# A change to a kernel

A Trainium2 kernel in raw Bass. Each change is traced through the code before it is run; then its result is given, and at the end why.

## The inputs

From the reference program:

~~~python
kernel_name = 'mk_adaln_ffn_d2_seqx_r4_42fb34'
~~~

The reference program's inputs, by name, type and shape:

~~~text
x: float32 [4, 512, 512]
fside_BxSxS_0: float32 [4, 512, 512]
cond_512: float32 [4, 128]
L0_cond_w: float32 [512]
L0_cond_u: float32 [512]
L0_ffn_W: float32 [512, 512]
L0_ffn_gate_w: float32 [8, 512]
L0_ffn_A: float32 [8, 16, 512]
L0_ffn_B: float32 [8, 512, 16]
L1_cond_w: float32 [512]
L1_cond_u: float32 [512]
L1_ffn_router_w: float32 [512, 8]
L1_ffn_Wa: float32 [8, 512, 128]
L1_ffn_Wb: float32 [8, 128, 512]
~~~

## The kernel

This version passes the check below. Parts that the changes do not touch are left out, as marked.

~~~python
from contextlib import ExitStack
from math import log
import concourse.bass as bass
from concourse import mybir
F32 = mybir.dt.float32
F32R = mybir.dt.float32r
U32 = mybir.dt.uint32
ALU = mybir.AluOpType
ACT = mybir.ActivationFunctionType
AX = mybir.AxisListType
P = 128
B, T, C = 4, 512, 512
CT = C // P
TT = T // P
NE = 8
RANK0 = 16
ALPHA = 16.0
# ... lines 18 to 23 left out
SMALL = 10
def build(nc, xT, kT, cond, wu_dram, w_ffn0, gate0, lora_a, lora_b, router1, wa1, wb1, out,
          comb_dram):
    with ExitStack() as ctx:
        def sb(name, shape, dt=F32):
            return ctx.enter_context(nc.sbuf_tensor(name, shape, dt))
        def sem(name):
            return ctx.enter_context(nc.semaphore(name))
        x_sb = sb("x_sb", [P, B * CT * T])
        k_sb = sb("k_sb", [P, CT, T])
        cond0 = sb("cond0", [P, CT, T])
        cond1 = sb("cond1", [P, CT, T])
        cond1_hi = sb("cond1_hi", [P, CT, T], F32R)
        cond1_lo = sb("cond1_lo", [P, CT, T], F32R)
        wffn = sb("wffn", [P, CT, C])
        wgate = sb("wgate", [P, CT, NE])
        wrouter = sb("wrouter", [P, CT, NE])
        wlora_a = sb("wlora_a", [P, CT, P])
        wlora_b = sb("wlora_b", [P, C])
        wa_hi = sb("wa_hi", [P, NE, CT, P], F32R)
        wa_lo = sb("wa_lo", [P, NE, CT, P], F32R)
        wb_hi = sb("wb_hi", [P, NE, C], F32R)
        wb_lo = sb("wb_lo", [P, NE, C], F32R)
        eu = sb("eu", [P, CT, T])
        fd = sb("fd", [P, CT, T])
# ... lines 49 to 54 stand in the diff
        hs = sb("hs", [P, 2, T])
        hs_hi = sb("hs_hi", [P, 2, T], F32R)
        hs_lo = sb("hs_lo", [P, 2, T], F32R)
        ident = sb("ident", [P, P])
        ones = sb("ones", [P, 2])
        iota = sb("iota", [P, TT, 2, NE])
# ... lines 61 to 68 stand in the diff
        ln_gain = sb("ln_gain", [P, B])
        lntiny = sb("lntiny", [P, 2])
        lg = sb("lg", [P, TT, NE])
        mx_ready = sb("mx_ready", [P, 1])
        mx = sb("mx", [P, TT, 8])
# ... lines 74 to 83 left out
        acc = ctx.enter_context(nc.psum_tensor("acc", [P, 4, T], F32))
        hb = ctx.enter_context(nc.psum_tensor("hb", [P, 3, T], F32))
        mis = ctx.enter_context(nc.psum_tensor("mis", [P, T], F32))
        lgp = [mis[:, 0:32].rearrange("p (t e) -> p t e", t=TT), mis[:, 32:64].rearrange("p (t e) -> p t e", t=TT)]
        ssp = mis[:, 64:64 + TT]
        stage = x_sb[:, 2 * CT * T:4 * CT * T]
        cond_bc = comb[:, 0, :]
        x_in, c_in, wu_in, wf_in, wg_in = sem("x_in"), sem("c_in"), sem("wu_in"), sem("wf_in"), sem("wg_in")
        raw_in = sem("raw_in")
# ... lines 93 to 103 stand in the diff
        lorah_done, cond0_used, wrep_done, wrep_evac, lorah_used = sem("lorah_done"), sem("cond0_used"), sem("wrep_done"), sem("wrep_evac"), sem("lorah_used")
        ffn0_done, acc_read, ct_done, ct_evac = sem("ffn0_done"), sem("acc_read"), sem("ct_done"), sem("ct_evac")
        h_done, hs_done, hi_done, lo_done, exp_out_done = (sem(n) for n in ("h_done", "hs_done", "hi_done", "lo_done", "exp_out_done"))
        ffn1_done = sem("ffn1_done")
# ... lines 108 to 144 stand in the diff
            sp.dma_start(wu[:], wu_dram).then_inc(wu_in, 16)
            for ct in range(CT):
                sp.dma_start(k_sb[:, ct, :], kT[0, ct]).then_inc(k_in[ct], 16)
            sp.dma_start(x_sb[:, 0:CT * T], xT[0]).then_inc(x_in, 16)
            sp.dma_start(wgate[:], gate0).then_inc(wf_in, 16)
            sp.dma_start(wlora_a[:], lora_a).then_inc(wf_in, 16)
            sp.dma_start(wffn[:], w_ffn0).then_inc(wf_in, 16)
            sp.dma_start(wlora_b[:], lora_b).then_inc(wf_in, 16)
            sp.dma_start(wrouter[:], router1).then_inc(wf_in, 16)
# ... lines 154 to 202 stand in the diff
        def _(dve):
            V = nc.vector
            dve.wait_ge(c_in, 16)
            V.tensor_reduce(tf[:], cond_bc.rearrange("p (b d) -> p b d", b=B), AX.X, ALU.add).then_inc(setup_v, 1)
            V.memset(lntiny[:, 0:1], LN_TINY).then_inc(setup_v, 1)
# ... lines 208 to 219 left out
            dve.wait_ge(setup_v, 11)
            V.tensor_scalar(om[:], dec[:], -1.0, 1.0, ALU.mult, ALU.add).then_inc(setup_v, 1)
            dve.wait_ge(setup_v, 12)
            V.scalar_tensor_tensor(omd2[:], dec[:], 1.0, om[:], ALU.add, ALU.mult).then_inc(decay_done, 1)
            dve.wait_ge(decay_done, 1)
# ... lines 225 to 231 stand in the diff
            def forward(tile):
                b, l, ct = tile
                d = col(dec, b, l, ct).broadcast_to([P, T])
                dve.wait_ge(ekv_done, s_of(b, l, ct) + 1)
                for f in (fd, fn):
                    V.tensor_tensor_scan(f[:, ct, :], d, f[:, ct, :], 0.0, ALU.mult, ALU.add).then_inc(fwd_done, 1)
            def backward(tile):
# ... lines 239 to 246 left out
                dve.wait_ge(exp_done, s * 2 + 2)
                V.tensor_tensor(fd[:, ct, :], fd[:, ct, :], eu[:, ct, :], ALU.add).then_inc(den_done, 1)
            def ratio(tile):
                b, l, ct = tile
# ... lines 251 to 285 stand in the diff
                    dve.wait_ge(lnss_done, b + 1)
                    V.tensor_scalar(rn[:], rn[:], log(NORM_MIN ** 2 * SS_SCALE), None, ALU.max).then_inc(ssmax_done, 1)
                    dve.wait_ge(rn_done, b + 1)
                    V.tensor_tensor(lg[:], lgp[1], rn[:].unsqueeze(2).broadcast_to([P, TT, NE]), ALU.mult).then_inc(small, 1)
                sync_to(1)
                V.memset(mx_ready[:], 0.0)
                for t in range(TT):
                    last = V.max(mx[:, t, :], lg[:, t, :])
                last.then_inc(small, 1)
                sync_to(2)
                V.tensor_tensor(dlt[:], mx[:, :, 1], mx[:, :, 0], ALU.subtract).then_inc(small, 1)
                for t in range(TT):
                    last = V.max_index(mi[:, t, :], mx[:, t, :], lg[:, t, :])
                last.then_inc(small, 1)
                sync_to(4)
                V.tensor_copy(idxf[:], mi[:, :, 0:2]).then_inc(small, 1)
                dve.wait_ge(edl_done, z + 1)
                V.tensor_scalar(den2[:], edl[:], 1.0, None, ALU.add).then_inc(small, 1)
                sync_to(5)
                dve.wait_ge(consts_done, 3 + NE)
                V.tensor_tensor(oh[:], iota[:], idxf[:].unsqueeze(3).broadcast_to([P, TT, 2, NE]), ALU.is_equal).then_inc(small, 1)
                sync_to(6)
                V.reciprocal(rec2[:], den2[:]).then_inc(small, 1)
                sync_to(8)
                gain = ALPHA if l == 0 else 1.0
                V.tensor_scalar(wp[:, :, 0], rec2[:], gain, None, ALU.mult)
                V.scalar_tensor_tensor(wp[:, :, 1], edl[:], gain, rec2[:], ALU.mult, ALU.mult).then_inc(small, 1)
                sync_to(9)
                V.tensor_tensor(oh[:], oh[:], wp[:].unsqueeze(3).broadcast_to([P, TT, 2, NE]), ALU.mult).then_inc(small, 1)
                sync_to(10)
                if l == 0:
                    wide = (oh[:, :, j, :].unsqueeze(3).broadcast_to([P, TT, NE, RANK0]) for j in range(2))
                    V.tensor_tensor(lora_h[:].rearrange("p (t e r) -> p t e r", t=TT, e=NE), *wide, ALU.add).then_inc(cw_done, 1)
                else:
                    V.tensor_tensor(cw[:], oh[:, :, 0, :], oh[:, :, 1, :], ALU.add).then_inc(cw_done, 1)
            def weigh_lora(b):
                dve.wait_ge(lorah_done, b * 4 + 4)
                dve.wait_ge(wrep_evac, b + 1)
                V.tensor_tensor(lora_h[:], hb[:, 0, :], lora_h[:], ALU.mult).then_inc(lorah_used, 1)
            def residual0(b):
                for o in range(CT):
                    dve.wait_ge(ffn0_done, b * 4 + (o + 1))
                    V.tensor_tensor(x_tile(b, o), acc[:, o, :], x_tile(b, o), ALU.add).then_inc(acc_read, 1)
# ... lines 329 to 381 stand in the diff
            nc.scalar.preload_act_table_set("natural_log_exp_and_others")
            act.wait_ge(wu_in, 16)
            A(wu[:, 0], wu[:, 0], ACT.Exp).then_inc(setup_a, 1)
            act.wait_ge(setup_a, 1)
            A(wu[:, 0], wu[:, 0], ACT.Exp, scale=-1.0).then_inc(setup_a, 1)
            act.wait_ge(setup_v, 1)
            A(tf[:], tf[:], ACT.Exp, scale=-1.0).then_inc(setup_a, 1)
            def exps(tile):
                b, l, ct = tile
# ... lines 391 to 409 stand in the diff
                A(fd[:, ct, :], fd[:, ct, :], ACT.Ln, bias=lntiny[:, 0:1]).then_inc(lnd_done, 1)
            def inverse_den(tile):
                b, l, ct = tile
                act.wait_ge(lnd_done, s_of(b, l, ct) + 1)
                A(fd[:, ct, :], fd[:, ct, :], ACT.Exp, scale=-1.0).then_inc(y_done, 1)
            def sigmoid(tile, step):
                b, l, ct = tile
                s, buf = s_of(b, l, ct), sig[:, ct % 2, :]
                if step == 0:
                    act.wait_ge(xc_done, s + 1)
                    A(buf, buf, ACT.Exp, scale=-1.0).then_inc(sig_exp, 1)
                elif step == 1:
                    act.wait_ge(sig_exp, s + 1)
# ... lines 423 to 431 stand in the diff
                if with_sig:
                    sigmoid(tiles[n - 1], 0)
                if 0 <= n < len(tiles):
                    scale(tiles[n])
                if with_sig:
                    sigmoid(tiles[n - 1], 1)
                if 0 <= n - 1 < len(tiles):
                    log_den(tiles[n - 1])
                if with_sig:
                    sigmoid(tiles[n - 1], 2)
                if 0 <= n - 1 < len(tiles):
                    inverse_den(tiles[n - 1])
            def edl_step(b, l):
# ... lines 445 to 460 stand in the diff
                A(rn[:], ssp, ACT.Ln, scale=SS_SCALE, bias=lntiny[:, 0:1]).then_inc(lnss_done, 1)
                act.wait_ge(ssmax_done, b + 1)
                A(rn[:], rn[:], ACT.Exp, scale=-0.5, bias=lntiny[:, 1:2]).then_inc(rn_done, 1)
                edl_step(b, 1)
            def evac_combT(f):
                act.wait_ge(ct_done, f + 1)
                A(combT, hb[0:NE, 1, :], ACT.Copy).then_inc(ct_evac, 1)
            def weights_hi(which, c):
                act.wait_ge(raw_in, 16 * (which + 1))
                hi = (wa_hi[:].rearrange("p e k r -> p (e k r)"), wb_hi[:].rearrange("p e o -> p (e o)"))[which]
                A(hi[:, c * 1024:(c + 1) * 1024], stage[:, c * 1024:(c + 1) * 1024], ACT.Copy).then_inc(whi_done, 1)
            act.wait_ge(setup_v, 7)
# ... lines 473 to 516 stand in the diff
            G.memset(ident[:], 0.0).then_inc(consts_done, 1)
            pool.wait_ge(consts_done, 1)
            G.affine_select(out=ident[:], in_=ident[:], compare_op=ALU.not_equal, fill=1.0, base=0,
                            pattern=[[-1, P]], channel_multiplier=1).then_inc(consts_done, 1)
            G.memset(ones[:], 1.0).then_inc(consts_done, 1)
            for e in range(NE):
# ... lines 523 to 529 stand in the diff
                s = s_of(b, l, ct)
                pool.wait_ge(den_done, s + 1)
                G.tensor_tensor(eu[:, ct, :], eu[:, ct, :], k_sb[:, ct, :], ALU.mult).then_inc(g_done, 1)
# ... lines 533 to 543 stand in the diff
            def lo_part(f, e):
                n = f * 8 + e
# ... lines 546 to 563 stand in the diff
                how = ("p e k r -> p (e k r)", "p e o -> p (e o)")[which]
                part = slice(c * 1024, (c + 1) * 1024)
                last = G.tensor_tensor(lo[:].rearrange(how)[:, part], stage[:, part],
# ... lines 567 to 644 stand in the diff
            def hidden(f, e):
                if e == 2:
                    pe.wait_ge(ct_evac, f + 1)
                n = 0
                for k in range(CT):
                    for w, c in ((wa_hi, cond1_hi), (wa_hi, cond1_lo), (wa_lo, cond1_hi)):
                        mm = MM(hb[:, (e + 2) % 3, :], w[:, e, k, :], c[:, k, :], start=n == 0, stop=n == 3 * CT - 1)
                        n += 1
                mm.then_inc(h_done, 1)
            def expert_out(f, e):
# ... lines 655 to 661 stand in the diff
                    if e == NE - 1:
# ... lines 663 to 695 stand in the diff
    "wa1": (P, NE * CT * P), "wb1": (P, NE * C),
# ... lines 697 to 730 left out
~~~

## The check

Each version is built for the chip and then run in the instruction-level simulator with its race detector on. The run must end, and the outputs must be finite and agree with the reference within bounds. A version can fail by a data race, a semaphore race, a deadlock, NaN or inf, wrong values, a read of memory that it has not written, or a refusal by the build. The simulator fills memory that was never written with NaN and refuses most reads of bytes that still belong to an earlier tile.

## Change 1, to the kernel above

~~~diff
--- before.py
+++ after.py
@@ -49,6 +49,7 @@
         fn = sb("fn", [P, CT, T])
         sig = sb("sig", [P, 2, T])
         lora_h = sb("lora_h", [P, T])
+        sq = sb("sq", [P, T])
         ss = sb("ss", [P, T])
         combT = ss[0:NE, :]
         comb = sb("comb", [P, 4, T])
@@ -61,8 +62,6 @@
         wu = sb("wu", [P, 2, 2, CT])
         dec = sb("dec", [P, B * 2 * CT])
         omd2 = sb("omd2", [P, B * 2 * CT])
-        omd2_now = sb("omd2_now", [P, 2 * CT])
-        gain_now = sb("gain_now", [P, 2])
         om = sb("om", [P, B * 2 * CT])
         tf = sb("tf", [P, B])
         half = sb("half", [P, B])
@@ -93,11 +92,12 @@
         k_in = [sem(f"k_in{i}") for i in range(CT)]
         comb_in = [sem(f"comb_in{i}") for i in range(4)]
         comb_out, y_out = sem("comb_out"), sem("y_out")
-        consts_done, setup_v, setup_a, decay_done, now_done = (sem(n) for n in ("consts_done", "setup_v", "setup_a", "decay_done", "now_done"))
+        consts_done, setup_v, setup_a, decay_done = (sem(n) for n in ("consts_done", "setup_v", "setup_a", "decay_done"))
         kc_done, fwd_done, bwd_done, den_done, ratio_done = (sem(n) for n in ("kc_done", "fwd_done", "bwd_done", "den_done", "ratio_done"))
         exp_done, scaled_done, lnd_done, y_done = (sem(n) for n in ("exp_done", "scaled_done", "lnd_done", "y_done"))
         ekv_done, g_done, num_done = sem("ekv_done"), sem("g_done"), sem("num_done")
-        xc_done, sig_exp, sig_ln, sig_done, cond_done = (sem(n) for n in ("xc_done", "sig_exp", "sig_ln", "sig_done", "cond_done"))
+        xc_done, sig_exp, sig_ln, sig_done = (sem(n) for n in ("xc_done", "sig_exp", "sig_ln", "sig_done"))
+        cond_done = [sem("cond0_done"), sem("cond1_done")]
         sq_steps, ss_done = sem("sq_steps"), sem("ss_done")
         logits_done, small, edl_done, cw_done = sem("logits_done"), sem("small"), sem("edl_done"), sem("cw_done")
         lnss_done, ssmax_done, rn_done = sem("lnss_done"), sem("ssmax_done"), sem("rn_done")
@@ -108,37 +108,23 @@
         c1hi_done, c1lo_done = sem("c1hi_done"), sem("c1lo_done")
         whi_done, wlo_done = sem("whi_done"), sem("wlo_done")
         block = ctx.enter_context(nc.Block())
-        def isint(b, n):
-            return isinstance(b, int) and b == n
-        def isfirst(b):
-            return isint(b, 0)
+        GROUPS = [(0, 0), (1, 0), (0, 1), (2, 0), (1, 1), (3, 0), (2, 1), (3, 1)]
         def group(b, l):
-            if l == 0:
-                return 0 if isint(b, 0) else b * 2 - 1
-            return 2 * B - 1 if isint(b, B - 1) else b * 2 + 2
+            return GROUPS.index((b, l))
         def s_of(b, l, ct):
             return group(b, l) * CT + ct
+        ACC = [(0, 0), (1, 0), (0, 1), (2, 0), (1, 1), (3, 0), (2, 1), (3, 1)]
+        def acc_count(b, l, o):
+            return ACC.index((b, l)) * CT + o + 1
+        def acc_before(b, l, o):
+            return acc_count(b, l, o) - CT
         def x_tile(b, ct):
-            if isinstance(b, int):
-                return x_sb[:, (b * CT + ct) * T:(b * CT + ct + 1) * T]
-            return x_sb[:, bass.ds(b * (CT * T) + ct * T, T)]
+            return x_sb[:, (b * CT + ct) * T:(b * CT + ct + 1) * T]
         def col(t, b, l, ct):
-            if isinstance(b, int):
-                i = b * 8 + l * 4 + ct
-                return t[:, i:i + 1]
-            return t[:, bass.ds(b * 8 + (l * 4 + ct), 1)]
-        def x1_count(b, o):
-            return o + 1 if isfirst(b) else b * 8 + (o - 3)
-        def y_count(f, o):
-            return 8 * f + o + 5 if isint(f, B - 1) else f * 8 + (o + 9)
-        def tiles_of(b, first, last):
-            groups = ([(0, 0)] if first else []) + ([] if last else [(b + 1, 0)]) + [(b, 1)]
-            return [(bb, l, ct) for bb, l in groups for ct in range(CT)], CT * (len(groups) - 1)
-        def turns(eng, turn):
-            turn(0, True, False)
-            with eng.Fori(1, B - 1) as b:
-                turn(b, False, False)
-            turn(B - 1, False, True)
+            return t[:, b * 8 + l * 4 + ct:b * 8 + l * 4 + ct + 1]
+        def tiles_of(b):
+            groups = [[(0, 0), (1, 0), (0, 1)], [(2, 0), (1, 1)], [(3, 0), (2, 1)], [(3, 1)]][b]
+            return [(bb, l, ct) for bb, l in groups for ct in range(CT)]
         @block.sync
         def _(sp):
             sp.dma_start(cond_bc, cond.partition_broadcast(P)).then_inc(c_in, 16)
@@ -154,49 +140,53 @@
             sp.wait_ge(x_in, 16)
             sp.dma_start(x_sb[:, CT * T:2 * CT * T], xT[1]).then_inc(x_in, 16)
             sp.dma_start(stage, wa1).then_inc(raw_in, 16)
-            def k_load(b, l, cts=range(CT)):
+            def k_load(b, l, *cts):
                 for ct in cts:
                     sp.wait_ge(g_done, s_of(b, l, ct) - 3)
-                    src = kT[b, ct] if isinstance(b, int) else kT[bass.ds(b, 1), ct].rearrange("a p t -> (a p) t")
-                    sp.dma_start(k_sb[:, ct, :], src).then_inc(k_in[ct], 16)
-            def turn(b, first, last):
-                if not last:
-                    k_load(b + 1, 0)
-                k_load(b, 1, (0, 1))
-                if first:
-                    sp.wait_ge(wlo_done, 1)
-                    sp.dma_start(stage, wb1).then_inc(raw_in, 16)
-                k_load(b, 1, (2, 3))
-                if first:
-                    sp.wait_ge(wlo_done, 2)
-                    for n in (2, 3):
-                        sp.wait_ge(x_in, 16 * n)
-                        sp.dma_start(x_sb[:, n * CT * T:(n + 1) * CT * T], xT[n]).then_inc(x_in, 16)
-                else:
-                    comb_store(b - 1)
-                    comb_loads(b - 1, 0)
-                    comb_loads(b - 1, 4)
-                    store(b - 1)
+                    sp.dma_start(k_sb[:, ct, :], kT[b, ct]).then_inc(k_in[ct], 16)
             def comb_store(f):
                 sp.wait_ge(ct_evac, f + 1)
                 sp.dma_start(comb_dram, combT).then_inc(comb_out, 16)
                 sp.wait_ge(comb_out, f * 16 + 16)
-            def comb_loads(f, e0):
-                for e in range(e0, e0 + 4):
+            def comb_load(f, *experts):
+                for e in experts:
                     if e >= 4:
-                        sp.wait_ge(hs_done, f * 8 + (e - 3))
-                    else:
-                        sp.wait_ge(acc_read, f * 8 + 4)
+                        sp.wait_ge(hs_done, f * 8 + e - 3)
+                    elif f > 0:
+                        sp.wait_ge(acc_read, acc_count(f - 1, 1, 0))
                     sp.dma_start(comb[:, e % 4, :], comb_dram[e, :].partition_broadcast(P)).then_inc(comb_in[e % 4], 16)
             def store(f):
                 for o in range(CT):
-                    sp.wait_ge(acc_read, y_count(f, o))
-                    dst = out[f, :, o, :] if isinstance(f, int) else out[bass.ds(f, 1), :, o, :].rearrange("a p t -> (a p) t")
-                    sp.dma_start(dst, x_tile(f, o)).then_inc(y_out, 16)
-            turns(sp, turn)
+                    sp.wait_ge(acc_read, acc_count(f, 1, o))
+                    sp.dma_start(out[f, :, o, :], x_tile(f, o)).then_inc(y_out, 16)
+            k_load(1, 0, 0, 1, 2, 3)
+            k_load(0, 1, 0, 1)
+            sp.wait_ge(wlo_done, 1)
+            sp.dma_start(stage, wb1).then_inc(raw_in, 16)
+            k_load(0, 1, 2, 3)
+            sp.wait_ge(wlo_done, 2)
+            for n in (2, 3):
+                sp.wait_ge(x_in, 16 * n)
+                sp.dma_start(x_sb[:, n * CT * T:(n + 1) * CT * T], xT[n]).then_inc(x_in, 16)
+            for b in range(1, B):
+                if b + 1 < B:
+                    k_load(b + 1, 0, 0, 1, 2, 3)
+                else:
+                    k_load(b, 1, 0, 1, 2, 3)
+                comb_store(b - 1)
+                comb_load(b - 1, 0, 1, 2, 3)
+                if b + 1 < B:
+                    k_load(b, 1, 0, 1)
+                    comb_load(b - 1, 4)
+                    k_load(b, 1, 2)
+                    comb_load(b - 1, 5)
+                    k_load(b, 1, 3)
+                    comb_load(b - 1, 6, 7)
+                else:
+                    comb_load(b - 1, 4, 5, 6, 7)
+                store(b - 1)
             comb_store(B - 1)
-            comb_loads(B - 1, 0)
-            comb_loads(B - 1, 4)
+            comb_load(B - 1, *range(NE))
             store(B - 1)
             sp.wait_ge(y_out, 16 * B * CT)
         @block.vector
@@ -225,7 +215,7 @@
             def cut(tile):
                 b, l, ct = tile
                 dve.wait_ge(k_in[ct], group(b, l) * 16 + 16)
-                if not (isfirst(b) and l == 0):
+                if (b, l) != (0, 0):
                     dve.wait_ge(ratio_done, s_of(b, l, ct) - 3)
                 V.tensor_scalar(fd[:, ct, :], k_sb[:, ct, :], CLAMP, None, ALU.min).then_inc(kc_done, 1)
                 V.tensor_scalar(eu[:, ct, :], k_sb[:, ct, :], wu[:, 1, l, ct:ct + 1], CLAMP, ALU.add, ALU.min).then_inc(kc_done, 1)
@@ -251,35 +241,33 @@
                 s = s_of(b, l, ct)
                 dve.wait_ge(y_done, s + 1)
                 dve.wait_ge(num_done, s + 1)
-                if l == 1 and not isfirst(b):
-                    dve.wait_ge(c1lo_done, b * 4 + (ct - 3))
-                    dve.wait_ge(logits_done, b * 2 + 1)
+                if l == 1 and b > 0:
+                    dve.wait_ge(c1lo_done, b * 4 + ct - 3)
+                    dve.wait_ge(logits_done, group(b - 1, 1) + 1)
                 dst = cond1[:, ct, :] if l else fn[:, ct, :]
                 V.scalar_tensor_tensor(dst, fd[:, ct, :], 1.0 / DEN_MIN, fn[:, ct, :], ALU.min, ALU.mult).then_inc(ratio_done, 1)
-            def cut_x(b, l, ct):
+            def cut_x(tile):
+                b, l, ct = tile
                 if l == 0:
                     dve.wait_ge(x_in, b * 16 + 16)
                 else:
-                    dve.wait_ge(acc_read, x1_count(b, ct))
-                if not (isfirst(b) and l == 0 and ct < 2):
-                    dve.wait_ge(cond_done, s_of(b, l, ct) - 1)
+                    dve.wait_ge(acc_read, acc_count(b, 0, ct))
+                s = s_of(b, l, ct)
+                if s >= 2:
+                    pb, pl = GROUPS[(s - 2) // CT]
+                    dve.wait_ge(cond_done[pl], pb * CT + (s - 2) % CT + 1)
                 V.tensor_scalar(sig[:, ct % 2, :], x_tile(b, ct), X_MIN, None, ALU.max).then_inc(xc_done, 1)
-            def condition(b, l, ct):
-                s, r2 = s_of(b, l, ct), ct % 2
+            def condition1(b, ct):
+                s = s_of(b, 1, ct)
                 dve.wait_ge(sig_done, s + 1)
                 dve.wait_ge(ratio_done, s + 1)
-                if l == 0:
-                    if not isfirst(b):
-                        dve.wait_ge(cond0_used, b * 4 + (ct - 3))
-                    V.tensor_tensor(cond0[:, ct, :], fn[:, ct, :], sig[:, r2, :], ALU.mult).then_inc(cond_done, 1)
-                else:
-                    V.tensor_tensor(cond1[:, ct, :], cond1[:, ct, :], sig[:, r2, :], ALU.mult).then_inc(cond_done, 1)
+                V.tensor_tensor(cond1[:, ct, :], cond1[:, ct, :], sig[:, ct % 2, :], ALU.mult).then_inc(cond_done[1], 1)
             def top2(b, l):
                 z = group(b, l)
                 n0 = z * SMALL
                 def sync_to(n):
                     dve.wait_ge(small, n0 + n)
-                dve.wait_ge(logits_done, b * 2 + 1 if l == 0 else z + 1)
+                dve.wait_ge(logits_done, z + 1)
                 if l == 0:
                     V.tensor_copy(lg[:], lgp[0]).then_inc(small, 1)
                 else:
@@ -329,53 +317,86 @@
             def weigh(f, e):
                 n = f * 8 + e
                 dve.wait_ge(h_done, n + 1)
-                dve.wait_ge(comb_in[e % 4], f * 32 + (e // 4 * 16 + 16))
+                dve.wait_ge(comb_in[e % 4], f * 32 + e // 4 * 16 + 16)
                 if e >= 2:
                     dve.wait_ge(lo_done, n - 1)
-                else:
-                    dve.wait_ge(acc_read, f * 8 + 4)
+                elif f > 0:
+                    dve.wait_ge(acc_read, acc_count(f - 1, 1, 0))
                 V.tensor_tensor(hs[:, e % 2, :], hb[:, (e + 2) % 3, :], comb[:, e % 4, :], ALU.mult).then_inc(hs_done, 1)
             def residual1(f):
                 for o in range(CT):
                     dve.wait_ge(ffn1_done, f * 4 + (o + 1))
                     V.tensor_tensor(x_tile(f, o), acc[:, o, :], x_tile(f, o), ALU.add).then_inc(acc_read, 1)
-            def tick(n, tiles):
+            def tick(n, b):
+                tiles = tiles_of(b)
                 if 0 <= n + 1 < len(tiles):
                     cut(tiles[n + 1])
-                if 0 <= n - 1 < len(tiles):
-                    cut_x(*tiles[n - 1])
                 if 0 <= n < len(tiles):
                     forward(tiles[n])
                 if 0 <= n - 1 < len(tiles):
+                    cut_x(tiles[n - 1])
                     backward(tiles[n - 1])
                 if 0 <= n - 2 < len(tiles):
                     ratio(tiles[n - 2])
-                    condition(*tiles[n - 2])
-            def turn(b, first, last):
-                tiles, m = tiles_of(b, first, last)
-                for n in range(-1, m):
-                    tick(n, tiles)
-                top2(b, 0)
-                if not first:
-                    top2(b - 1, 1)
-                weigh_lora(b)
-                residual0(b)
-                tick(m, tiles)
-                if not first:
-                    weigh(b - 1, 0)
-                for n in range(1, CT + 2):
-                    if not first:
-                        weigh(b - 1, n)
-                    tick(m + n, tiles)
-                if not first:
-                    weigh(b - 1, 6)
-                    weigh(b - 1, 7)
-                    residual1(b - 1)
-            turns(dve, turn)
-            top2(B - 1, 1)
+                    if tiles[n - 2][1] == 1:
+                        condition1(tiles[n - 2][0], tiles[n - 2][2])
+            for n in range(-1, 6):
+                tick(n, 0)
+            top2(0, 0)
+            tick(6, 0)
+            weigh_lora(0)
+            tick(7, 0)
+            residual0(0)
+            for n in range(8, 12):
+                tick(n, 0)
+            top2(1, 0)
+            tick(12, 0)
+            weigh_lora(1)
+            tick(13, 0)
+            residual0(1)
+            top2(0, 1)
+            for n in range(-1, 2):
+                tick(n, 1)
+            weigh(0, 0)
+            weigh(0, 1)
+            for n in range(2, 8):
+                tick(n, 1)
+                weigh(0, n)
+            tick(8, 1)
+            residual1(0)
+            tick(9, 1)
+            tick(-1, 2)
+            tick(0, 2)
+            top2(2, 0)
+            tick(1, 2)
+            top2(1, 1)
+            weigh_lora(2)
+            tick(2, 2)
+            residual0(2)
+            weigh(1, 0)
+            weigh(1, 1)
+            for n in range(2, 8):
+                tick(n + 1, 2)
+                weigh(1, n)
+            tick(9, 2)
+            residual1(1)
+            tick(-1, 3)
+            tick(0, 3)
+            top2(3, 0)
+            top2(2, 1)
+            weigh_lora(3)
+            residual0(3)
+            weigh(2, 0)
+            weigh(2, 1)
+            for n in range(1, 6):
+                tick(n, 3)
+                weigh(2, n + 1)
+            weigh(2, 7)
+            residual1(2)
+            top2(3, 1)
             for e in range(NE):
-                weigh(B - 1, e)
-            residual1(B - 1)
+                weigh(3, e)
+            residual1(3)
         @block.scalar
         def _(act):
             A = nc.scalar.activation
@@ -391,19 +412,11 @@
                 for n, buf in enumerate((fd, eu)):
                     act.wait_ge(kc_done, s_of(b, l, ct) * 2 + (n + 1))
                     A(buf[:, ct, :], buf[:, ct, :], ACT.Exp).then_inc(exp_done, 1)
-            def scale_of(b, l, ct):
-                if isinstance(b, int):
-                    return col(omd2, b, l, ct)
-                return omd2_now[:, (1 - l) * CT + ct:(1 - l) * CT + ct + 1]
-            def fetch_now(b):
-                A(omd2_now[:], omd2[:, bass.ds(b * 8 + CT, 2 * CT)], ACT.Copy).then_inc(now_done, 1)
-                A(gain_now[:], ln_gain[:, bass.ds(b, 2)], ACT.Copy).then_inc(now_done, 1)
-                act.wait_ge(now_done, b * 2)
             def scale(tile):
                 b, l, ct = tile
                 for n, f in enumerate((fd, fn)):
                     act.wait_ge(fwd_done, s_of(b, l, ct) * 2 + (n + 1))
-                    A(f[:, ct, 0:T - 1], f[:, ct, 0:T - 1], ACT.Copy, scale=scale_of(b, l, ct)).then_inc(scaled_done, 1)
+                    A(f[:, ct, 0:T - 1], f[:, ct, 0:T - 1], ACT.Copy, scale=col(omd2, b, l, ct)).then_inc(scaled_done, 1)
             def log_den(tile):
                 b, l, ct = tile
                 act.wait_ge(den_done, s_of(b, l, ct) + 1)
@@ -423,9 +436,9 @@
                     A(buf, buf, ACT.Ln, bias=1.0).then_inc(sig_ln, 1)
                 else:
                     act.wait_ge(sig_ln, s + 1)
-                    gain = ln_gain[:, b:b + 1] if isinstance(b, int) else gain_now[:, 1 - l:2 - l]
-                    A(buf, buf, ACT.Exp, scale=-1.0, bias=gain).then_inc(sig_done, 1)
-            def tick(n, tiles):
+                    A(buf, buf, ACT.Exp, scale=-1.0, bias=ln_gain[:, b:b + 1]).then_inc(sig_done, 1)
+            def tick(n, b):
+                tiles = tiles_of(b)
                 if 0 <= n + 1 < len(tiles):
                     exps(tiles[n + 1])
                 with_sig = 0 <= n - 1 < len(tiles)
@@ -445,16 +458,17 @@
                 act.wait_ge(small, group(b, l) * SMALL + 3)
                 A(edl[:], dlt[:], ACT.Exp).then_inc(edl_done, 1)
             def split_hi(f, ct):
-                act.wait_ge(acc_read, f * 8 + 4)
-                act.wait_ge(cond_done, s_of(f, 1, ct) + 1)
+                if f > 0:
+                    act.wait_ge(h_done, f * 8)
+                act.wait_ge(cond_done[1], f * 4 + ct + 1)
                 A(cond1_hi[:, ct, :], cond1[:, ct, :], ACT.Copy).then_inc(c1hi_done, 1)
             def hi_part(f, e):
                 n = f * 8 + e
                 act.wait_ge(hs_done, n + 1)
                 if e >= 2:
-                    act.wait_ge(exp_out_done, f * 7 + (e - 1))
-                else:
-                    act.wait_ge(acc_read, f * 8 + 4)
+                    act.wait_ge(exp_out_done, f * 7 + e - 1)
+                elif f > 0:
+                    act.wait_ge(acc_read, acc_count(f - 1, 1, 0))
                 A(hs_hi[:, e % 2, :], hs[:, e % 2, :], ACT.Copy).then_inc(hi_done, 1)
             def gates1(b):
                 act.wait_ge(logits_done, group(b, 1) + 1)
@@ -473,44 +487,74 @@
             A(ln_gain[:], ln_gain[:], ACT.Ln).then_inc(setup_a, 1)
             act.wait_ge(setup_a, 4)
             act.wait_ge(decay_done, 1)
-            def turn(b, first, last):
-                tiles, m = tiles_of(b, first, last)
-                if not first and not last:
-                    fetch_now(b)
-                tick(-1, tiles)
-                if not first:
-                    for ct in range(CT):
-                        split_hi(b - 1, ct)
-                for n in range(m):
-                    tick(n, tiles)
-                    if first and 2 <= n < 6:
-                        weights_hi(0, n - 2)
-                edl_step(b, 0)
-                if not first:
-                    gates1(b - 1)
+            def wrep_to_sbuf(b):
                 act.wait_ge(wrep_done, b + 1)
                 A(lora_h[:], hb[:, 1, :], ACT.Copy).then_inc(wrep_evac, 1)
-                if not first:
-                    evac_combT(b - 1)
-                tick(m, tiles)
-                if not first:
-                    hi_part(b - 1, 0)
-                for n in range(1, CT + 2):
-                    if not first:
-                        hi_part(b - 1, n)
-                    tick(m + n, tiles)
-                    if first and n < 5:
-                        weights_hi(1, n - 1)
-                if not first:
-                    hi_part(b - 1, 6)
-                    hi_part(b - 1, 7)
-            turns(act, turn)
+            for n in range(-1, 6):
+                tick(n, 0)
+                if n >= 2:
+                    weights_hi(0, n - 2)
+            edl_step(0, 0)
+            tick(6, 0)
+            wrep_to_sbuf(0)
+            tick(7, 0)
+            for n in range(8, 12):
+                tick(n, 0)
+                weights_hi(1, n - 8)
+            edl_step(1, 0)
+            tick(12, 0)
+            wrep_to_sbuf(1)
+            tick(13, 0)
             for ct in range(CT):
-                split_hi(B - 1, ct)
-            gates1(B - 1)
-            evac_combT(B - 1)
+                split_hi(0, ct)
+            gates1(0)
+            tick(-1, 1)
+            evac_combT(0)
+            tick(0, 1)
+            tick(1, 1)
+            hi_part(0, 0)
+            hi_part(0, 1)
+            for n in range(2, 8):
+                tick(n, 1)
+                hi_part(0, n)
+            tick(8, 1)
+            tick(9, 1)
+            tick(-1, 2)
+            for ct in range(CT):
+                split_hi(1, ct)
+            tick(0, 2)
+            edl_step(2, 0)
+            tick(1, 2)
+            gates1(1)
+            wrep_to_sbuf(2)
+            tick(2, 2)
+            evac_combT(1)
+            hi_part(1, 0)
+            hi_part(1, 1)
+            for n in range(2, 8):
+                tick(n + 1, 2)
+                hi_part(1, n)
+            tick(9, 2)
+            tick(-1, 3)
+            for ct in range(CT):
+                split_hi(2, ct)
+            tick(0, 3)
+            edl_step(3, 0)
+            gates1(2)
+            wrep_to_sbuf(3)
+            evac_combT(2)
+            hi_part(2, 0)
+            hi_part(2, 1)
+            for n in range(1, 6):
+                tick(n, 3)
+                hi_part(2, n + 1)
+            hi_part(2, 7)
+            for ct in range(CT):
+                split_hi(3, ct)
+            gates1(3)
+            evac_combT(3)
             for e in range(NE):
-                hi_part(B - 1, e)
+                hi_part(3, e)
         @block.gpsimd
         def _(pool):
             G = nc.gpsimd
@@ -523,7 +567,11 @@
                 G.memset(iota[:, :, :, e:e + 1], float(e)).then_inc(consts_done, 1)
             def ekv_step(tile):
                 b, l, ct = tile
-                pool.wait_ge(exp_done, s_of(b, l, ct) * 2 + 1)
+                s = s_of(b, l, ct)
+                if s >= CT:
+                    pb, pl = GROUPS[s // CT - 1]
+                    pool.wait_ge(cond_done[pl], pb * CT + ct + 1)
+                pool.wait_ge(exp_done, s * 2 + 1)
                 G.tensor_tensor(fn[:, ct, :], fd[:, ct, :], k_sb[:, ct, :], ALU.mult).then_inc(ekv_done, 1)
             def numerator(tile):
                 b, l, ct = tile
@@ -533,11 +581,21 @@
                 pool.wait_ge(g_done, s + 1)
                 pool.wait_ge(bwd_done, s * 2 + 2)
                 G.tensor_tensor(fn[:, ct, :], fn[:, ct, :], eu[:, ct, :], ALU.add).then_inc(num_done, 1)
-            def tick(n, tiles):
+            def condition0(b, ct):
+                s = s_of(b, 0, ct)
+                pool.wait_ge(sig_done, s + 1)
+                pool.wait_ge(ratio_done, s + 1)
+                if b > 0:
+                    pool.wait_ge(cond0_used, b * 4 + ct - 3)
+                G.tensor_tensor(cond0[:, ct, :], fn[:, ct, :], sig[:, ct % 2, :], ALU.mult).then_inc(cond_done[0], 1)
+            def tick(n, b):
+                tiles = tiles_of(b)
                 if 0 <= n + 1 < len(tiles):
                     ekv_step(tiles[n + 1])
                 if 0 <= n - 1 < len(tiles):
                     numerator(tiles[n - 1])
+                if 0 <= n - 2 < len(tiles) and tiles[n - 2][1] == 0:
+                    condition0(tiles[n - 2][0], tiles[n - 2][2])
             def split_lo(f, ct):
                 pool.wait_ge(c1hi_done, f * 4 + (ct + 1))
                 G.tensor_tensor(cond1_lo[:, ct, :], cond1[:, ct, :], cond1_hi[:, ct, :].bitcast(F32), ALU.subtract).then_inc(c1lo_done, 1)
@@ -546,18 +604,18 @@
                 pool.wait_ge(hi_done, n + 1)
                 G.tensor_tensor(hs_lo[:, e % 2, :], hs[:, e % 2, :], hs_hi[:, e % 2, :].bitcast(F32), ALU.subtract).then_inc(lo_done, 1)
             def squares(b, ct):
-                pool.wait_ge(cond_done, s_of(b, 1, ct) + 1)
+                pool.wait_ge(cond_done[1], b * 4 + ct + 1)
                 n0 = b * 6
                 if ct == 0:
-                    if not isfirst(b):
+                    if b > 0:
                         pool.wait_ge(comb_out, b * 16)
                     G.tensor_tensor(ss[:], cond1[:, 0, :], cond1[:, 0, :], ALU.mult).then_inc(sq_steps, 1)
                     return
                 if ct > 1:
                     pool.wait_ge(sq_steps, n0 + (2 * ct - 1))
-                G.tensor_tensor(lora_h[:], cond1[:, ct, :], cond1[:, ct, :], ALU.mult).then_inc(sq_steps, 1)
+                G.tensor_tensor(sq[:], cond1[:, ct, :], cond1[:, ct, :], ALU.mult).then_inc(sq_steps, 1)
                 pool.wait_ge(sq_steps, n0 + 2 * ct)
-                G.tensor_tensor(ss[:], ss[:], lora_h[:], ALU.add).then_inc(ss_done if ct == CT - 1 else sq_steps, 1)
+                G.tensor_tensor(ss[:], ss[:], sq[:], ALU.add).then_inc(ss_done if ct == CT - 1 else sq_steps, 1)
             def weights_lo(which, c):
                 pool.wait_ge(whi_done, which * 4 + c + 1)
                 hi, lo = ((wa_hi, wa_lo), (wb_hi, wb_lo))[which]
@@ -567,78 +625,118 @@
                                        hi[:].rearrange(how)[:, part].bitcast(F32), ALU.subtract)
                 if c == 3:
                     last.then_inc(wlo_done, 1)
-            def turn(b, first, last):
-                tiles, m = tiles_of(b, first, last)
-                tick(-1, tiles)
-                if not first:
-                    split_lo(b - 1, 0)
-                    split_lo(b - 1, 1)
-                for n in range(m):
-                    tick(n, tiles)
-                    if first and 2 <= n < 6:
-                        weights_lo(0, n - 2)
-                    elif not first and n < 2:
-                        split_lo(b - 1, n + 2)
-                if last:
-                    split_lo(b - 1, 2)
-                    split_lo(b - 1, 3)
-                tick(m, tiles)
-                if not first:
-                    lo_part(b - 1, 0)
-                for n in range(1, CT + 2):
-                    if not first:
-                        lo_part(b - 1, n)
-                    tick(m + n, tiles)
-                    if first and n < 5:
-                        weights_lo(1, n - 1)
-                    if n >= 2:
-                        squares(b, n - 2)
-                if not first:
-                    lo_part(b - 1, 6)
-                    lo_part(b - 1, 7)
-            turns(pool, turn)
+            for n in range(-1, 12):
+                tick(n, 0)
+                if 2 <= n < 6:
+                    weights_lo(0, n - 2)
+                if n >= 8:
+                    weights_lo(1, n - 8)
+                if n >= 10:
+                    squares(0, n - 10)
+            for n in (12, 13):
+                tick(n, 0)
+                squares(0, n - 10)
             for ct in range(CT):
-                split_lo(B - 1, ct)
+                split_lo(0, ct)
+            for n in range(-1, 2):
+                tick(n, 1)
+            lo_part(0, 0)
+            lo_part(0, 1)
+            for n in range(2, 8):
+                tick(n, 1)
+                if n >= 6:
+                    squares(1, n - 6)
+                lo_part(0, n)
+            for n in (8, 9):
+                tick(n, 1)
+                squares(1, n - 6)
+            for n in (-1, 0):
+                tick(n, 2)
+                split_lo(1, 2 * n + 2)
+                split_lo(1, 2 * n + 3)
+            tick(1, 2)
+            tick(2, 2)
+            lo_part(1, 0)
+            lo_part(1, 1)
+            for n in range(2, 8):
+                tick(n + 1, 2)
+                if n >= 5:
+                    squares(2, n - 5)
+                lo_part(1, n)
+            tick(9, 2)
+            squares(2, 3)
+            for n in (-1, 0):
+                tick(n, 3)
+                split_lo(2, 2 * n + 2)
+                split_lo(2, 2 * n + 3)
+            lo_part(2, 0)
+            lo_part(2, 1)
+            for n in range(1, 6):
+                tick(n, 3)
+                if n >= 2:
+                    squares(3, n - 2)
+                lo_part(2, n + 1)
+            lo_part(2, 7)
+            for ct in range(CT):
+                split_lo(3, ct)
             for e in range(NE):
-                lo_part(B - 1, e)
+                lo_part(3, e)
         @block.tensor
         def _(pe):
             MM = nc.tensor.matmul
             pe.wait_ge(wf_in, 16 * 5)
             pe.wait_ge(consts_done, 3 + NE)
-            def router_token(b, t):
-                if t == 0:
-                    pe.wait_ge(cond_done, s_of(b, 1, CT - 1) + 1)
-                for k in range(CT):
-                    MM(lgp[1][:, t, :], cond1[:, k, t * P:(t + 1) * P], wrouter[:, k, :], start=k == 0, stop=k == CT - 1)
-            def norms(b):
+            def router1_step(b):
+                if b + 1 < B:
+                    pe.wait_ge(small, group(b + 1, 0) * SMALL + 1)
+                pe.wait_ge(cond_done[1], b * 4 + 4)
+                for t in range(TT):
+                    for k in range(CT):
+                        MM(lgp[1][:, t, :], cond1[:, k, t * P:(t + 1) * P], wrouter[:, k, :], start=k == 0, stop=k == CT - 1)
                 pe.wait_ge(ss_done, b + 1)
                 for t in range(TT):
                     mm = MM(ssp[:, t:t + 1], ss[:, t * P:(t + 1) * P], ones[:, 0:1], start=True, stop=True)
                 mm.then_inc(logits_done, 1)
-            def ffn0(b, first):
+            def lora_in(b, k):
+                MM(hb[:, 0, :], wlora_a[:, k, :], cond0[:, k, :], start=k == 0, stop=k == CT - 1).then_inc(lorah_done, 1)
+            def gate0_logits(b, t, k, start):
+                mm = MM(lgp[0][:, t, :], cond0[:, k, t * P:(t + 1) * P], wgate[:, k, :], start=start, stop=k == CT - 1,
+                        skip_group_check=True)
+                if t == TT - 1 and k == CT - 1:
+                    mm.then_inc(logits_done, 1)
+            def ffn0_tile(b, k, gates):
+                for o in range(CT):
+                    gates(o)
+                    if k == 0 and b > 0:
+                        pe.wait_ge(acc_read, acc_before(b, 0, o))
+                    mm = MM(acc[:, o, :], wffn[:, k, o * P:(o + 1) * P], cond0[:, k, :], start=k == 0, stop=False)
+                mm.then_inc(cond0_used, 1)
+            def ffn0_arriving(b):
                 for k in range(CT):
-                    pe.wait_ge(cond_done, s_of(b, 0, k) + 1)
-                    MM(hb[:, 0, :], wlora_a[:, k, :], cond0[:, k, :], start=k == 0, stop=k == CT - 1).then_inc(lorah_done, 1)
-                    for o in range(CT):
-                        if k == 0 and not first:
-                            pe.wait_ge(acc_read, b * 8 + (o - 7))
-                        mm = MM(lgp[0][:, o, :], cond0[:, k, o * P:(o + 1) * P], wgate[:, k, :], start=k == 0 and o == 0,
-                                stop=k == CT - 1, skip_group_check=True)
-                        if k == CT - 1 and o == CT - 1:
-                            mm.then_inc(logits_done, 1)
-                        mm = MM(acc[:, o, :], wffn[:, k, o * P:(o + 1) * P], cond0[:, k, :], start=k == 0, stop=False)
-                    mm.then_inc(cond0_used, 1)
-            def lora(b):
+                    pe.wait_ge(cond_done[0], b * 4 + k + 1)
+                    lora_in(b, k)
+                    ffn0_tile(b, k, lambda t: gate0_logits(b, t, k, k == 0 and t == 0))
+            def ffn0_gates_first(b):
+                pe.wait_ge(cond_done[0], b * 4 + 4)
+                for k in range(CT):
+                    lora_in(b, k)
+                def gates(t):
+                    for k in range(CT):
+                        gate0_logits(b, t, k, k == 0)
+                ffn0_tile(b, 0, gates)
+            def lora_weights(b):
                 pe.wait_ge(cw_done, group(b, 0) + 1)
                 for t in range(TT):
                     mm = MM(hb[:, 1, t * P:(t + 1) * P], lora_h[:, t * P:(t + 1) * P], ident[:], start=True, stop=True)
                 mm.then_inc(wrep_done, 1)
+            def lora_out(b):
                 pe.wait_ge(lorah_used, b + 1)
                 for o in range(CT):
                     MM(acc[:, o, :], wlora_b[:, o * P:(o + 1) * P], lora_h[:], start=False, stop=True).then_inc(ffn0_done, 1)
             def turn_comb(f):
                 pe.wait_ge(cw_done, group(f, 1) + 1)
+                if f + 1 < B:
+                    pe.wait_ge(wrep_evac, f + 2)
                 for t in range(TT):
                     mm = MM(hb[0:NE, 1, t * P:(t + 1) * P], cw[:, t, :], ident[:], start=True, stop=True)
                 mm.then_inc(ct_done, 1)
@@ -655,7 +753,7 @@
                 pe.wait_ge(lo_done, f * 8 + (e + 1))
                 for o in range(CT):
                     if e == 0:
-                        pe.wait_ge(acc_read, y_count(f - 1, o) if isint(f, B - 1) else x1_count(f + 1, o))
+                        pe.wait_ge(acc_read, acc_before(f, 1, o))
                     for n, (w, h) in enumerate(((wb_hi, hs_hi), (wb_hi, hs_lo), (wb_lo, hs_hi))):
                         mm = MM(acc[:, o, :], w[:, e, o * P:(o + 1) * P], h[:, e % 2, :], start=e == 0 and n == 0,
                                 stop=e == NE - 1 and n == 2)
@@ -663,33 +761,41 @@
                         mm.then_inc(ffn1_done, 1)
                 if e < NE - 1:
                     mm.then_inc(exp_out_done, 1)
-            def ffn1_start(f):
+            def ffn1_first(f):
                 pe.wait_ge(c1lo_done, f * 4 + 4)
                 pe.wait_ge(wlo_done, 2)
                 hidden(f, 0)
             def ffn1_rest(f):
-                turn_comb(f)
                 hidden(f, 1)
                 for e in range(NE):
                     if e + 2 < NE:
                         hidden(f, e + 2)
                     expert_out(f, e)
-            def turn(b, first, last):
-                ffn0(b, first)
-                if not first:
-                    for t in range(TT):
-                        router_token(b - 1, t)
-                    norms(b - 1)
-                    ffn1_start(b - 1)
-                lora(b)
-                if not first:
-                    ffn1_rest(b - 1)
-            turns(pe, turn)
-            for t in range(TT):
-                router_token(B - 1, t)
-            norms(B - 1)
-            ffn1_start(B - 1)
-            ffn1_rest(B - 1)
+            def no_gates(t):
+                pass
+            for b in (0, 1):
+                ffn0_arriving(b)
+                lora_weights(b)
+                lora_out(b)
+            router1_step(0)
+            ffn1_first(0)
+            turn_comb(0)
+            ffn1_rest(0)
+            for b in (2, 3):
+                ffn0_gates_first(b)
+                ffn0_tile(b, 1, no_gates)
+                router1_step(b - 1)
+                ffn0_tile(b, 2, no_gates)
+                lora_weights(b)
+                ffn0_tile(b, 3, no_gates)
+                turn_comb(b - 1)
+                lora_out(b)
+                ffn1_first(b - 1)
+                ffn1_rest(b - 1)
+            router1_step(3)
+            ffn1_first(3)
+            turn_comb(3)
+            ffn1_rest(3)
 _SHAPES = {
     "xT": (B, P, CT, T), "kT": (B, CT, P, T), "cond": (1, B * P), "wu": (P, 2, 2, CT), "w_ffn0": (P, CT, C),
     "gate0": (P, CT, NE), "lora_a": (P, CT, P), "lora_b": (P, C), "router1": (P, CT, NE),
~~~

### Trace

1. Hunks in order.
- Allocations: `sq` [P,T] added; `omd2_now`, `gain_now` removed.
- Semaphores: `now_done` goes; `cond_done` becomes a pair indexed by l.
- Helpers: `GROUPS`, `ACC`, `acc_count`, `acc_before`, `tiles_of` replace the runtime-index forms.
- SP: k loads, comb stores/loads and output stores unrolled.
- DVE: waits in `ratio`/`cut_x`; `condition` keeps only l=1; `tick` and the schedule are rewritten.
- ACT: scale and gain are read directly; `split_hi` waits `h_done`; new schedule.
- Pool: `ekv_step` waits `cond_done`, `condition0` is new, `squares` uses `sq`; new schedule.
- PE: router, gate, lora and ffn0 pieces split and reordered over `mis`, `hb`, `acc`.

2. Space, bytes per partition. x_sb 32768; k_sb, cond0, cond1, its hi and lo, wffn 49152; wgate and wrouter 256; lora weights 4096; wa/wb hi and lo 65536; eu, fd, fn 24576; sig 4096; lora_h, ss 4096; comb 8192; hs trio 12288; ident, ones, iota 776. That is 205832, and `sq` makes 207880. The Trainium skill (SBUF) gives about 208 KiB usable, so about 5,000 remain. Printed small tensors (wu 64; dec, omd2, om 128 each; lg, mx 128 each) use under 1 KiB; the left-out ones cannot be summed, but their uses are at most [P,TT,2,NE]-sized.

3. Numbering. `GROUPS.index` gives (1,0)=1, (0,1)=2, (2,0)=3, (1,1)=4, (3,0)=5, (2,1)=6, (3,1)=7. DVE calls top2 in exactly that order, ACT's edl steps follow it, and PE raises `logits_done` by ffn0(0), ffn0(1), router(0), ffn0(2), router(1), ffn0(3), router(2), router(3). The residual calls follow `ACC`. Ten `small` increments per top2 match SMALL.

4. `fn` and `sig`. Can ekv overwrite `fn` before Pool's condition0 has read it? For s=4, `pool.wait_ge(cond_done[0], ct + 1)`; for s=12 the predecessor is (0,1), so `cond_done[1] >= 1`, after ratio and condition1. `cut_x` at s=2 waits for tile 0; at s=12 it waits for s=10 = (0,1,2), `cond_done[1] >= 3`. Each counter has one incrementing engine, in b order. The waits cover the last reader.

5. Does that loop deadlock? DVE tick n does cut_x(n-1), needing condition(n-3), which Pool does in tick n-1. That needs sig (ACT tick n-2) and ratio(n-3) (DVE tick n-1). Pool tick n-1 also needs exps(n) and bwd(n-2), both from tick n-1. Every dependency points back.

6. `cond0`. For b=3, ct=3 Pool waits `cond0_used >= 12`, ffn0_tile(2,3), in Pool tick(5,2). PE reaches that after router1_step(1) (batch-1 data) and lora_weights(2), which needs top2(2,0). DVE does that between tick(0,2) and tick(1,2). The gate and lora matmuls reading cond0[k] are issued no later than the tile whose last matmul increments; the skill (TensorE) states that matmuls complete in program order.

7. `lora_h` and `sq`. top2(b+1,0) waits `logits_done`, raised after lora_out(b) on PE, so lora_h is free. `sq`: ct=2 waits `n0+3`, the add that read ct=1; ct=3 waits `n0+5`. Across b, squares(b+1,0) waits `comb_out >= (b+1)*16`; the comb store follows evac_combT, PE, and ss_done, so the last sq read is finished.

8. Bank `mis` holds lgp0, lgp1 and ssp, so PE writes could collide with DVE or ACT reads. router1_step(0) waits `small >= 11`, top2(1,0)'s copy; router1_step(1) waits 31; router1_step(2) 51. ffn0_gates_first(2) follows turn_comb(0), `cw_done >= 3`, hence top2(0,1), which had waited rn_done from ACT. ffn0_arriving(1) follows `cw_done >= 1`. router1_step(3) has no small wait, but follows turn_comb(2), `cw_done >= 7`, which lies past top2(3,0) and top2(2,1). No reader is left unordered.

9. Accumulation bits. Arriving: only k=0,t=0 starts; the skill (PSUM) says the other columns then find clear bits and overwrite. Gates-first: each t runs k=0..3 whole with `start=k == 0`; clearing bits leaves finished columns' data. Router starts fall after gate groups are complete. Sums are right in both forms.

10. `hb`. Bank 1: turn_comb(f) waits `wrep_evac >= f+2`; hidden e=2 waits ct_evac; lora_weights(2) follows expert_out(0,7), so weigh(0,5) has read. Bank 0: lora_in(2) follows weigh(0,7) through lo_done 8; hidden(1,1) follows `lorah_used >= 3`. Bank 2: hidden(f,3) follows expert_out(f,0). ffn1_first(1) meets weigh(0,6) already done.

11. `acc`. ffn0_tile(2,0) waits 9+o, residual1(0); ffn0_tile(1,0) waits 1+o; expert_out(0,0) waits 5+o, residual0(1); expert_out(3,0) waits 25+o, residual1(2). DVE reads bank o while PE writes bank o+1, which are distinct.

12. Suspicion: hi_part(f,1) waits only `acc_count(f-1,1,0)`, yet PE may still read hs_hi[1] for o=1..3 of expert 7. It also waits hs_done, and weigh(f,1) waited h_done of hidden(f,1), issued after expert_out(f-1,7). Ordered.

13. `cond1` and its split. ratio(1,1,ct) waits c1lo_done ct+1 and `logits_done >= 3`; the router step had waited ss_done, covering squares. split_hi(1) waits `h_done >= 8`, all hidden reads of f=0; split_lo follows c1hi.

14. SP, b=1. k_load(2,0) needs g_done up to 12 from batch 0; comb_store(0) needs ACT after tick(-1,1); k_load(1,1,0) and ct=1 need 13 and 14, Pool ticks 1 and 2. comb_load 4 needs hs_done 1; ct=2 needs 15 (tick 3), ct=3 needs 16 (tick 4). DVE cuts these at ticks 3 to 6, and weigh(0,4) comes after tick 4. No cycle. For b=2, k_load(2,1,0) follows evac_combT(1), after tick(2,2); the first cut is in tick(3,2). squares(1,0) waits comb_out 16 after PE's turn_comb(0), already released. For b=3, k_load(3,1) needs 25..28, batch 2.

15. comb slots. `comb_load(f>0, 0..3)` waits residual1(f-1); slot reuse waits `f*8 + e - 3`; waits of 16 and 32 per f match two loads. comb[0]'s use as cond_bc at setup lies before ct_evac through DVE and PE. comb_store(f+1) follows store(f), hence all weighs.

16. Stage and x. wb1 waits wlo_done 1 (Pool tick 5); x 2 and 3 wait wlo_done 2; cut_x(2,0) waits x_in 48. Operands stay legal: condition0 and `sq` on Pool are SBUF only. Direct `ln_gain[:, b:b+1]` and `col(omd2, ...)` are [P,1] with static offsets, ready after setup_a 4 and decay_done.

17. Weighing: no fault was found. The riskiest new access is the reordered PE writing `mis`, closed by `pe.wait_ge(small, group(b + 1, 0) * SMALL + 1)` and the cw_done waits. Next is Pool's read of `fn` and `sig`, closed by the split `cond_done`. The forecast is a pass; the remaining risk lies in long cross-engine schedules and unseen lines.

Verdict before the run: it passes the check (chance of passing: 83 in 100).

### Result

The version passed the check.

## Why change 1 passed

A near version failed with a data race:

~~~text
RaceCondition: Single-core race (core 0)
WRITE(lora_h) without proper synchronization with prior op WRITE(lora_h) which is Pool instruction #68, but this WRITE is only synchronized with Pool instructions through #62.
Prior Instruction I-2359 :  PL TensorTensor wait:S[cond1_done]>=2 out=[dt.float32@lora_h_set:[[512, 128], [1, 512]]] in=[dt.float32@cond1_set+512:[[2048, 128], [1, 512]], dt.float32@cond1_set+512:[[2048, 128], [1, 512]]] op=AluOpType.mult  update:S[sq_steps]++1
[cut]
~~~

From that version to this one:

~~~diff
--- before.py
+++ after.py
@@ -50,4 +50,5 @@
         sig = sb("sig", [P, 2, T])
         lora_h = sb("lora_h", [P, T])
+        sq = sb("sq", [P, T])
         ss = sb("ss", [P, T])
         combT = ss[0:NE, :]
@@ -171,12 +172,17 @@
                 if b + 1 < B:
                     k_load(b + 1, 0, 0, 1, 2, 3)
+                else:
+                    k_load(b, 1, 0, 1, 2, 3)
                 comb_store(b - 1)
                 comb_load(b - 1, 0, 1, 2, 3)
-                k_load(b, 1, 0, 1)
-                comb_load(b - 1, 4)
-                k_load(b, 1, 2)
-                comb_load(b - 1, 5)
-                k_load(b, 1, 3)
-                comb_load(b - 1, 6, 7)
+                if b + 1 < B:
+                    k_load(b, 1, 0, 1)
+                    comb_load(b - 1, 4)
+                    k_load(b, 1, 2)
+                    comb_load(b - 1, 5)
+                    k_load(b, 1, 3)
+                    comb_load(b - 1, 6, 7)
+                else:
+                    comb_load(b - 1, 4, 5, 6, 7)
                 store(b - 1)
             comb_store(B - 1)
@@ -608,7 +614,7 @@
                 if ct > 1:
                     pool.wait_ge(sq_steps, n0 + (2 * ct - 1))
-                G.tensor_tensor(lora_h[:], cond1[:, ct, :], cond1[:, ct, :], ALU.mult).then_inc(sq_steps, 1)
+                G.tensor_tensor(sq[:], cond1[:, ct, :], cond1[:, ct, :], ALU.mult).then_inc(sq_steps, 1)
                 pool.wait_ge(sq_steps, n0 + 2 * ct)
-                G.tensor_tensor(ss[:], ss[:], lora_h[:], ALU.add).then_inc(ss_done if ct == CT - 1 else sq_steps, 1)
+                G.tensor_tensor(ss[:], ss[:], sq[:], ALU.add).then_inc(ss_done if ct == CT - 1 else sq_steps, 1)
             def weights_lo(which, c):
                 pool.wait_ge(whi_done, which * 4 + c + 1)
~~~

The near version broke at `lora_h`; the other part of the diff, which moves the k loads of (3, 1) ahead of `comb_store(2)` on SP, is not what the message reports. The old kernel used it for LoRA weights and as Pool's scratch for squares. Its `top2` waited `logits_done, b * 2 + 1 if l == 0 else z + 1`. For batch 1 that is 3, an increment raised after `pe.wait_ge(ss_done, b + 1)`, so Pool's squares of batch 0 had finished.

The change waits `z + 1`, which for (1, 0) is 2: only ffn0 of batches 0 and 1. That needs Pool's `condition0` of (1, 0), done by Pool tick 9. `squares(0, 1)` comes at tick 11.

The near version still wrote scratch into `lora_h`. Its message names exactly that Pool multiply: a wait for `cond1_done` at 2, input `cond1_set+512`. The later `lora_h` write was ordered behind Pool only through #62, while the multiply is #68. The later instruction is cut off; it is likely DVE's expanded gate write in `top2(1, 0)`.

Here `G.tensor_tensor(sq[:], cond1[:, ct, :], cond1[:, ct, :], ALU.mult)` and the add reading `sq[:]` take Pool out of `lora_h`. Only DVE and ACT write it, and their semaphores with PE order those writes. The rule, from the message: two writes by different engines to the same bytes need an ordering path between them. The dropped order comes from the code.

On a chip. No chip run of this version is shown, and a pass in the simulator leaves that open.

The trace in hindsight. The forecast was right. Step 7 decides it, though only in part: it shows that `lora_h` is free after `lora_out(b)` and that `sq` is reused safely. It does not say that `sq` became necessary because the `top2` wait for (1, 0) fell from 3 to 2 and no longer covers `ss_done`. The closing step ranks `mis` as the riskiest access, while the near run broke at `lora_h`.

Recounted and holding: the 207880 bytes, `small` at 11, 31 and 51, `cond0_used` at 12, and `acc_read` at 1+o, 5+o, 9+o and 25+o. 

Step 2 rests partly on left-out small tensors; the build that passed settles that doubt about space. The pass also settles, for the simulator, the doubt about long schedules.

To carry over. When a schedule change weakens a counter wait, list every buffer that the old value protected through other engines, scratch reuse included. Check that each shared buffer has either a new ordering path or its own memory.
